# A change to a kernel

A Trainium2 kernel in Tile. Each change is traced through the code before it is run; then its result is given, and at the end why.

## The inputs

The reference program's inputs, by name, type and shape:

~~~text
L0_attn_x: float32 [2, 1024, 256]
L0_attn_Wq: float32 [256, 256]
L0_attn_Wk: float32 [256, 256]
L0_attn_Wv: float32 [256, 256]
L0_attn_Wp: float32 [256, 256]
L0_attn_bp: float32 [256]
L0_ffn_W_fc: float32 [1024, 256]
L0_ffn_W_proj: float32 [256, 1024]
L1_attn_wq_a: float32 [192, 256]
L1_attn_q_a_ln_w: float32 [192]
L1_attn_wq_b: float32 [3072, 192]
L1_attn_wkv_a: float32 [128, 256]
L1_attn_kv_a_ln_w: float32 [64]
L1_attn_wkv_b: float32 [4096, 64]
L1_attn_wo: float32 [256, 2048]
L1_ffn_w1: float32 [704, 256]
L1_ffn_w2: float32 [704, 256]
L1_ffn_w3: float32 [256, 704]
~~~

## The kernel

This version passes the check below. Parts that the changes do not touch are left out, as marked.

~~~python
from contextlib import ExitStack
import concourse.bass as bass
import concourse.tile as tile
from concourse import mybir
from concourse._compat import with_exitstack
from concourse.masks import make_identity
F32 = mybir.dt.float32
BF16 = mybir.dt.bfloat16
AF = mybir.ActivationFunctionType
ALU = mybir.AluOpType
AX = mybir.AxisListType
P = 128
B, S, E = 2, 1024, 256
NT = B * S // P
TB = S // P
KC = E // P
SC = 512
H0, D0 = 16, 16
HID0 = 1024
NH, NOPE, ROPE, VH = 16, 128, 64, 128
LQ, LKV = 192, 64
RC = LQ // 2
NPAIR = NH // 2
# ... lines 24 to 26 left out
QK_SCALE = (NOPE + ROPE) ** -0.5
MASKED = -3.0e38
@with_exitstack
def two_layers(ctx: ExitStack, tc: tile.TileContext, a: dict, out: bass.AP):
# ... lines 31 to 33 left out
    const = ctx.enter_context(tc.tile_pool(name="const", bufs=1))
    small = ctx.enter_context(tc.tile_pool(name="small", bufs=8))
    main = ctx.enter_context(tc.tile_pool(name="main", bufs=1))
    dram1 = ctx.enter_context(tc.tile_pool(name="dram1", bufs=1, space=bass.MemoryType.DRAM))
    x1 = dram1.tile([B * S, E], F32, tag="x1", name="x1")
    x1_d = x1.rearrange("(n p) e -> p n e", p=P)
    x_sb = main.tile([P, NT, E], F32, tag="x", name="x_sb")
    for g in range(4):
        nc.sync.dma_start(x_sb[:, 4 * g : 4 * g + 4, :], x_d[:, 4 * g : 4 * g + 4, :])
    ident = const.tile([P, P], F32, tag="ident", name="ident")
    make_identity(nc, ident)
    maskz = const.tile([P, SC], BF16, tag="maskz", name="maskz")
# ... lines 46 to 50 left out
    zeros = const.tile([P, 1], BF16, tag="zeros", name="zeros")
    nc.gpsimd.memset(zeros, 0.0)
    ones = const.tile([P, P], F32, tag="ones", name="ones")
    nc.gpsimd.memset(ones, 1.0)
    eps = {}
    for key, v in (("ln", 1e-5), ("rms0", 1.1920929e-07), ("rms1", 1e-6)):
        eps[key] = const.tile([P, 1], F32, tag=f"eps_{key}", name=f"eps_{key}")
        nc.gpsimd.memset(eps[key], v)
    turn = [0]
    def copy_out(dst, src, scale=None):
        turn[0] += 1
        if turn[0] % 2:
            if scale is None:
                nc.vector.tensor_copy(dst, src)
            else:
                nc.vector.tensor_scalar(dst, src, scale, None, ALU.mult)
        else:
            nc.scalar.activation(dst, src, AF.Copy, scale=1.0 if scale is None else scale)
    with ExitStack() as scope:
        l0 = scope.enter_context(tc.tile_pool(name="l0", bufs=1))
        l0t = scope.enter_context(tc.tile_pool(name="l0t", bufs=2))
        ps0 = scope.enter_context(tc.tile_pool(name="ps0", bufs=1, space=bass.MemoryType.PSUM))
        dram = scope.enter_context(tc.tile_pool(name="dram0", bufs=1, space=bass.MemoryType.DRAM))
        NG = 4 * B
        GC = 4 * D0
        def ps_pair():
            return ps0.tile([P, 2, SC], F32, tag="s", name="ps_s", bufs=2)
        def ps_bank():
            return ps0.tile([P, SC], F32, tag="m", name="ps_m", bufs=3)
        def temp(name):
            return l0t.tile([P, SC], F32, tag="temp", name=name, bufs=7)
        wqkv = main.tile([P, 8 * E], F32, tag="wC", name="wqkv")
        wqkv = wqkv[:, : 6 * E].rearrange("p (i c e) -> p i c e", i=3, c=KC)
        for i, key in ((1, "wk"), (0, "wq"), (2, "wv")):
            nc.scalar.dma_start(wqkv[:, i], a[key])
        wfc = main.tile([P, KC, HID0], F32, tag="wA", name="wfc")
        nc.gpsimd.dma_start(wfc, a["wfc"])
        wpr = main.tile([P, HID0 // P, E], F32, tag="wB", name="wpr")
        nc.gpsimd.dma_start(wpr, a["wpr"])
        wp = l0.tile([P, KC, E], F32, tag="wp", name="wp")
        nc.gpsimd.dma_start(wp, a["wp"])
        bp = l0.tile([P, E], F32, tag="bp", name="bp")
        nc.gpsimd.dma_start(bp, a["bp"])
        half1 = l0.tile([P, P], BF16, tag="half1", name="half1")
# ... lines 95 to 97 left out
        both = l0.tile([P, 2, H0, GC], F32, tag="stage", name="stage")
        stage = [both[:, 0], both[:, 1], both[:, 1]]
        for i in range(2):
            nc.gpsimd.memset(stage[i], float(i))
        both = l0.tile([P, 2, TB, P], F32, tag="nmx", name="nmx")
        nc.gpsimd.memset(both, 0.0)
        nmx = [both[:, 0], both[:, 1]]
        xnT = [main.tile([P, KC, S], F32, tag=f"xnT{b}", name=f"xnT0_{b}") for b in range(B)]
        mv = l0.tile([P, NT, 2], F32, tag="ln_mv", name="ln_mv")
        rstd = l0.tile([P, NT], F32, tag="ln_rstd", name="ln_rstd")
        def ln_stats(g):
            for n in range(4 * g, 4 * g + 4):
                st = small.tile([P, 6], F32, tag="ln_st", name="ln_st")
                nc.vector.bn_stats(st, x_sb[:, n, :])
                nc.vector.bn_aggr(mv[:, n, :], st)
            r = rstd[:, 4 * g : 4 * g + 4]
            nc.scalar.activation(r, mv[:, 4 * g : 4 * g + 4, 1], AF.Sqrt, bias=eps["ln"])
        def ln_rstd(g):
            r = rstd[:, 4 * g : 4 * g + 4]
            nc.vector.reciprocal(r, r)
        def ln_turn(xnT, n):
            pt = ps_bank()
            xn = temp("xn")
            for k in range(2):
                nc.vector.tensor_scalar(
                    xn[:, k * E : (k + 1) * E], x_sb[:, n + k, :], mv[:, n + k, 0:1],
                    rstd[:, n + k : n + k + 1], ALU.subtract, ALU.mult,
                )
                for kc in range(KC):
                    nc.tensor.transpose(
                        pt[:, (2 * kc + k) * P : (2 * kc + k + 1) * P],
                        xn[:, k * E + kc * P : k * E + (kc + 1) * P], ident,
                    )
            at = (n % TB) * P
            nc.scalar.copy(
                xnT[n // TB][:, :, at : at + 2 * P], pt.rearrange("p (c t) -> p c t", c=KC)
            )
        def ternary(w):
            t = {}
            def begin():
                t["wb"] = l0t.tile([P, SC], BF16, tag="q_wb", name="q_wb", bufs=1)
                nc.scalar.copy(t["wb"], w)
                t["ab"] = l0t.tile([P, SC], BF16, tag="q_ab", name="q_ab", bufs=1)
                nc.scalar.activation(t["ab"], t["wb"], AF.Abs)
            def scale():
                tot = ps_bank()
                nc.tensor.matmul(tot, half1, t["ab"], start=True, stop=True)
                t["sc"] = l0t.tile([P, SC], BF16, tag="q_sc", name="q_sc", bufs=1)
                nc.vector.tensor_scalar(t["sc"], tot, 1.0 / 64, 1e-8, ALU.mult, ALU.max)
                t["th"] = temp("q_th")
                nc.gpsimd.tensor_scalar(t["th"], t["sc"], 0.5 + 1.0 / 512, None, ALU.mult)
            def pick():
                pos = temp("q_pos")
                nc.vector.tensor_tensor(pos, t["wb"], t["th"], ALU.is_gt)
                neg = temp("q_neg")
                nc.vector.scalar_tensor_tensor(neg, t["th"], -1.0, t["wb"], ALU.mult, ALU.is_gt)
                nc.gpsimd.tensor_tensor(pos, pos, neg, ALU.subtract)
                nc.gpsimd.tensor_tensor(pos, pos, t["sc"], ALU.mult)
                nc.gpsimd.tensor_tensor(pos, pos, w, ALU.subtract)
                nc.gpsimd.tensor_tensor(w, w, pos, ALU.add)
            return begin, scale, pick
        rows, pend = {}, {}
        def project(b, i, m, n=None):
            if (b, i, m) not in pend:
                pend[b, i, m] = ps_pair()
            pw = pend[b, i, m]
            for k in range(2) if n is None else (n,):
                for kc in range(KC):
                    nc.tensor.matmul(
                        pw[:, k, :], wqkv[:, i, kc, m * P : (m + 1) * P],
                        xnT[b][:, kc, k * SC : (k + 1) * SC], start=(kc == 0), stop=(kc == KC - 1),
                    )
        def project_done(b, i, m):
            pw = pend.pop((b, i, m)).rearrange("p n s -> p (n s)")
            proj = l0t.tile([P, S], F32, tag="four", name=f"proj{i}_{b}_{m}", bufs=4)
            if m:
                nc.scalar.activation(proj, pw, AF.Copy, scale=0.25 if i == 0 else 1.0)
            elif i == 0:
                nc.vector.tensor_scalar(proj, pw, 0.25, None, ALU.mult)
            else:
                nc.vector.tensor_copy(proj, pw)
            if m == 0:
                rows[b, i] = dram.tile([2 * P, S], F32, tag=f"rows{b}{i}", name=f"rows{b}{i}")
            nc.sync.dma_start(rows[b, i][m * P : (m + 1) * P, :], proj)
        heads, values = {}, {}
        def gather(g, i):
            b, h4 = divmod(g, 4)
            st = stage[i]
            src = rows[b, i].rearrange("(j d) t -> d j t", d=D0)
            for c in range(4):
                at = 256 * c + GC * h4
                nc.sync.dma_start(st[32 * c : 32 * c + D0], src[:, :, at : at + GC])
            t = l0t.tile([P, S], F32, tag=f"head{i}", name=f"head{i}_{g}", bufs=1 if i == 2 else 3)
            to, fro = t.rearrange("p (t j) -> p t j", j=H0), st.rearrange("p j t -> p t j")
            if g == 0 and i == 1:
                nc.vector.tensor_copy(to, fro)
            else:
                nc.gpsimd.tensor_copy(to, fro)
            heads[g, i] = t
        def turn_values(g, half):
            if half == 0:
                values[g] = l0t.tile([P, TB, P], F32, tag="v", name=f"v_{g}")
            vT = heads[g, 2]
            pt = ps_bank()
            for j in range(4):
                nc.tensor.transpose(
                    pt[:, j * P : (j + 1) * P], vT[:, (4 * half + j) * P : (4 * half + j + 1) * P], ident
                )
            nc.scalar.copy(
                values[g][:, 4 * half : 4 * half + 4, :].rearrange("p j d -> p (j d)"), pt
            )
        def quad(t, c, rows=32):
            return t[32 * c : 32 * c + rows]
        MAXIMA = [(3, 0), (2, 0), (1, 0), (0, 0)] + [(i, 0) for i in range(4, 8)] + [
            (i, SC) for i in (7, 6, 5, 4)
        ]
        WEIGHTS = [(0, j) for j in range(4)] + [(1, j) for j in range(8)]
        WIDTH = [512, 384, 256, 128] + [512] * 4 + [512, 384, 256, 128]
        def maxima(g, n, pair):
            i, k0 = MAXIMA[n]
            w = WIDTH[n]
            k, q = heads[g, 1], heads[g, 0]
            tiles = []
            for c in pair:
                t = ps_bank()
                nc.tensor.matmul(
                    t[:, :w], quad(q, c, D0)[:, i * P : (i + 1) * P], quad(k, c, D0)[:, k0 : k0 + w],
                    start=True, stop=True, tile_position=(32 * c, 0),
                )
                tiles.append(t)
            def reduce():
                for c, t in zip(pair, tiles):
                    dst = nmx[g % 2][:, i, 32 * c + D0 : 32 * c + D0 + 1]
                    if k0 + w == (i + 1) * P:
                        junk = temp("junk")
                        nc.vector.tensor_tensor_reduce(
                            junk[:, :w], t[:, :w], maskz[:, SC - w :], -1.0, dst if k0 else 3.0e38,
                            ALU.add, ALU.min, dst,
                        )
                    else:
                        nc.vector.tensor_reduce(dst, t[:, :w], AX.X, ALU.max, negate=True)
            return reduce
        def finish(g, half):
            q = heads[g, 0][:, half * SC : (half + 1) * SC]
            pt = ps_bank()
            for i in range(4):
                nc.tensor.transpose(pt[:, i * P : (i + 1) * P], nmx[g % 2][:, 4 * half + i, :], ident)
            nc.vector.tensor_tensor(q, q, pt, ALU.add)
        held, box = {}, {}
        ctx_n = l0.tile([P, TB, E], F32, tag="ctx_n", name="ctx_n")
        def scores(g, n, pair):
            iq, j = WEIGHTS[n]
            k, q = heads[g, 1], heads[g, 0]
            w = WIDTH[n]
            at = (4 * iq + 4) * P - w
            if (g, n) not in held:
                held[g, n] = l0t.tile([P, 4, SC], F32, tag="p", name="p", bufs=3)
            p = held[g, n]
            t = ps_pair()
            for c in pair:
                nc.tensor.matmul(
                    t[:, c % 2, :w], quad(k, c, D0 + 1)[:, j * P : (j + 1) * P],
                    quad(q, c, D0 + 1)[:, at : at + w],
                    start=True, stop=True, tile_position=(32 * c, 0),
                )
            def weights():
                nc.scalar.activation(p[:, pair[0] : pair[0] + 2, :w], t[:, :, :w], AF.Exp)
                if j >= 4 * iq:
                    nc.gpsimd.affine_select(
                        out=p[:, pair[0] : pair[0] + 2, :P], in_=p[:, pair[0] : pair[0] + 2, :P],
                        compare_op=ALU.is_ge, fill=0.0, base=0,
                        pattern=[[0, 2], [1, P]], channel_multiplier=-1,
                    )
            return weights
        def product(g, n, part):
            iq, j = WEIGHTS[n]
            w = WIDTH[n]
            cut = w // 2 if w > 256 and j else w
            lo, hi = {0: (0, cut), 1: (cut, w), None: (0, w)}[part]
            if lo == hi:
                return
            p = held[g, n]
            if j == 0 and lo == 0:
                box["o"] = ps0.tile([P, SC], F32, tag="o", name="ps_o")
            for c in range(4):
                nc.tensor.matmul(
                    quad(box["o"], c)[:, SC - w + lo : SC - w + hi],
                    values[g][:, j, 32 * c : 32 * c + 32], p[:, c, lo:hi],
                    start=(j == 0), stop=(j == 4 * iq + 3), tile_position=(0, 32 * c),
                )
        def take(g, iq):
            box["oT", g, iq] = temp("oT")
            nc.scalar.copy(box["oT", g, iq], box["o"])
        def close(g, iq):
# ... lines 292 to 297 left out
            rinv = l0t.tile([P, 4, 4], F32, tag="rinv0", name="rinv0")
            nc.vector.reciprocal(rinv, got[:, :, :, D0])
            to = ctx_n[:, 4 * iq : 4 * iq + 4, :].rearrange("p i (c h d) -> p i c h d", c=4, h=4)
            nc.vector.tensor_tensor(
                to[:, :, :, h4, :], got[:, :, :, :D0],
                rinv.unsqueeze(3).to_broadcast([P, 4, 4, D0]), ALU.mult,
            )
        def project_out(b, i):
            pt = ps_bank()
            for m in range(2):
                nc.tensor.transpose(
                    pt[:, m * P : (m + 1) * P], ctx_n[:, i, m * P : (m + 1) * P], ident
                )
            ctxT = l0t.tile([P, 2, P], F32, tag="ctxT", name="ctxT")
            nc.scalar.copy(ctxT.rearrange("p m t -> p (m t)"), pt[:, : 2 * P])
            def rest():
                po = ps_bank()
                for m in range(2):
                    nc.tensor.matmul(
                        po[:, :E], ctxT[:, m, :], wp[:, m, :], start=(m == 0), stop=(m == 1)
                    )
                xt = x_sb[:, b * TB + i, :]
                nc.vector.tensor_tensor(xt, xt, po[:, :E], ALU.add)
            return rest
        NH0 = HID0 // P
        def ffn(n):
            f = {}
            def up(hc):
                if hc == 0:
                    f["acc"] = l0t.tile([P, SC], F32, tag="acc", name="acc")
                if hc % 2 == 0:
                    f["h", hc // 2] = l0t.tile([P, 2, SC], F32, tag="four", name="hT", bufs=4)
                ph = ps_bank()
                for kc in range(KC):
                    nc.tensor.matmul(
                        ph, wfc[:, kc, hc * P : (hc + 1) * P],
                        xnT[n // 2][:, kc, (n % 2) * SC : (n % 2 + 1) * SC],
                        start=(kc == 0), stop=(kc == KC - 1),
                    )
                h = f["h", hc // 2][:, hc % 2, :]
                r = temp("relu")
                nc.scalar.activation(r, ph, AF.Relu)
                nc.vector.tensor_tensor(h, r, r, ALU.mult)
                if hc == 0:
                    nc.gpsimd.tensor_tensor(f["acc"], h, h, ALU.mult)
                else:
                    sq = temp("sq")
                    nc.gpsimd.tensor_tensor(sq, h, h, ALU.mult)
                    nc.gpsimd.tensor_tensor(f["acc"], f["acc"], sq, ALU.add)
            def stat():
                pr = ps_bank()
                for t in range(4):
                    nc.tensor.matmul(
                        pr[:, t : t + 1], f["acc"][:, t * P : (t + 1) * P], ones[:, 0:1],
                        start=True, stop=True,
                    )
                f["rn"] = small.tile([P, 4], F32, tag="rn", name="rn")
                nc.scalar.activation(f["rn"], pr[:, 0:4], AF.Sqrt, bias=eps["rms0"], scale=1.0 / HID0)
                nc.vector.reciprocal(f["rn"], f["rn"])
            def down(t):
                po = ps_bank()
                for hc in range(NH0):
                    nc.tensor.matmul(
# ... lines 361 to 363 left out
                if t == 0:
                    stat()
                xt = x_sb[:, 4 * n + t, :]
                nc.vector.scalar_tensor_tensor(
                    xt, po[:, :E], f["rn"][:, t : t + 1], xt, ALU.mult, ALU.add
                )
            return [(1.7, lambda hc=hc: up(hc)) for hc in range(NH0)] + [
                (3.4, lambda t=t: down(t)) for t in range(4)
            ]
        fill = [x for n in range(B * S // SC) for x in ffn(n)]
        weight_steps = []
        for w in [wfc[:, c, h * SC : (h + 1) * SC] for h in range(2) for c in range(KC)] + [
            wpr[:, 2 * c : 2 * c + 2, :].rearrange("p c e -> p (c e)") for c in range(4)
        ]:
            weight_steps += ternary(w)
        xnT1, w1t, st = [], {}, {}
        ssq = l0.tile([P, NT], F32, tag="ssq", name="ssq")
        ssk = l0.tile([P, NT], F32, tag="ssk", name="ssk")
        kT = main.tile([P, B * S], F32, tag="kT", name="kT")
        def load1(key):
            if key in ("w1", "w2"):
                w1t[key] = l0.tile([P, 2048], F32, tag={"w1": "stage", "w2": "nmx"}[key], name=key)[
                    :, : KC * HID1P
                ].rearrange("p (c h) -> p c h", c=KC)
                nc.sync.dma_start(w1t[key], a[key])
            elif key == "w3":
                for i in range(2):
                    t = l0t.tile([P, S], F32, tag="head1", name=f"w3_{i}", bufs=3)
                    w1t[key, i] = t[:, : 3 * E].rearrange("p (c e) -> p c e", c=3)
                    nc.sync.dma_start(w1t[key, i], a[key][:, 3 * i : 3 * i + 3, :])
            else:
                t = l0t.tile([P, S], F32, tag="head2", name="wa", bufs=1)
                w1t[key] = t[:, : KC * 320].rearrange("p (c e) -> p c e", c=KC)
                nc.sync.dma_start(w1t[key], a[key])
                for k, shape in (("lnq", [RC, 2]), ("lnkv", [P, LKV])):
                    w1t[k] = l0.tile(shape, F32, tag=k, name=k)
                    nc.sync.dma_start(w1t[k], a[k])
                for k in ("cosk", "sink"):
                    w1t[k] = l0.tile([P, TB, 32], F32, tag=k, name=k)
                    nc.sync.dma_start(w1t[k], a[k])
        def ternary1(key):
# ... lines 405 to 410 left out
            tot = small.tile([P, len(parts)], F32, tag="tot", name="tot")
# ... lines 412 to 418 left out
            th = small.tile([P, 3], F32, tag="th", name="th")
# ... lines 420 to 431 left out
        def ffn1(n):
            f = {}
            def up(hc):
                if hc % 2 == 0:
                    f[hc // 2] = l0t.tile([P, 2, SC], F32, tag="four", name="hid", bufs=4)
                pw = []
                pair = ps_pair() if n >= 2 else None
                for i, key in enumerate(("w1", "w2")):
                    t = pair[:, i, :] if n >= 2 else ps_bank()
                    for kc in range(KC):
                        nc.tensor.matmul(
                            t, w1t[key][:, kc, hc * P : (hc + 1) * P],
                            xnT1[n // 2][:, kc, (n % 2) * SC : (n % 2 + 1) * SC],
                            start=(kc == 0), stop=(kc == KC - 1),
                        )
                    pw.append(t)
                sg = temp("sg")
                nc.scalar.activation(sg, pw[0], AF.Sigmoid)
                nc.vector.tensor_tensor(f[hc // 2][:, hc % 2, :], sg, pw[1], ALU.mult)
            def down(t):
                po = ps_bank()
                for hc in range(HC1):
                    nc.tensor.matmul(
                        po[:, :E], f[hc // 2][:, hc % 2, t * P : (t + 1) * P],
                        w1t["w3", hc // 3][:, hc % 3, :],
                        start=(hc == 0), stop=(hc == HC1 - 1),
                    )
                xt = x_sb[:, 4 * n + t, :]
                nc.vector.tensor_tensor(xt, xt, po[:, :E], ALU.add)
                if t == 3:
                    nc.sync.dma_start(x1_d[:, 4 * n : 4 * n + 4, :], x_sb[:, 4 * n : 4 * n + 4, :])
            return [(3.4, lambda hc=hc: up(hc)) for hc in range(HC1)] + [
                (2.6, lambda t=t: down(t)) for t in range(4)
            ]
        def down1(n):
            b = n // TB
            if n % TB == 0:
                st["qa", b] = l0t.tile([P, 4, SC], F32, tag="p", name="qa", bufs=3).rearrange(
                    "p c s -> p (c s)"
                )[:, : TB * LQ].rearrange("p (n r) -> p n r", n=TB)
                st["ckv", b] = l0t.tile([P, TB, P], F32, tag="v", name="ckv")
# ... lines 473 to 501 left out
        def keys1(b):
            ckv = st["ckv", b]
            kv = l0t.tile([P, SC], F32, tag="acc", name="kv").rearrange("p (n d) -> p n d", n=TB)
# ... lines 505 to 523 left out
        def turn_keys(b, n):
            pt = ps_bank()
            for k in range(4):
                nc.tensor.transpose(pt[:, k * P : (k + 1) * P], st["ckv", b][:, n + k, :], ident)
            copy_out(kT[:, b * S + n * P : b * S + (n + 4) * P], pt)
        qnT = {}
        def queries1(b, c, n):
            if b not in qnT:
                qnT[b] = main.tile([RC, 2, S], F32, tag=f"xnT{b}", name=f"qnT{b}")
            pt = ps_bank()
            for k in range(4):
                nc.tensor.transpose(
                    pt[:RC, k * P : (k + 1) * P], st["qa", b][:, n + k, c * RC : (c + 1) * RC], ident
                )
            nc.vector.tensor_scalar(
                qnT[b][:, c, n * P : (n + 4) * P], pt[:RC, :], w1t["lnq"][:, c : c + 1], None, ALU.mult
            )
        folded = {}
        def fold_load(p):
            if p == 0:
                folded["wm"] = main.tile([RC, 2, NPAIR, P], F32, tag="wA", name="wm")
                folded["wvo"] = main.tile([P, NPAIR, E], F32, tag="wB", name="wvo")
                folded["wo"] = l0.tile([P, 4, 2, E], F32, tag="ctx_n", name="fold_wo")
            t0 = l0t.tile([P, S], F32, tag="head0", name="fold0", bufs=3)
            t, at = {}, 0
            for key, width in (("wbn", LQ), ("wka", LKV), ("wva", LKV)):
                t[key] = t0[:, at : at + 2 * width].rearrange("p (h r) -> p h r", h=2)
                at += 2 * width
            t["wo"] = folded["wo"][:, p % 4]
            for key in ("wbn", "wka", "wva", "wo"):
                nc.sync.dma_start(t[key], a[key][:, 2 * p : 2 * p + 2, :])
            folded[p] = t
        def fold(p):
            if p + 2 < NPAIR:
                fold_load(p + 2)
            t = folded[p]
            pm = ps_bank()
            for c in range(2):
                for hh in range(2):
                    at = c * P + hh * LKV
                    nc.tensor.matmul(
                        pm[:RC, at : at + LKV], t["wbn"][:, hh, c * RC : (c + 1) * RC],
                        t["wka"][:, hh, :], start=True, stop=True,
                    )
            copy_out(folded["wm"][:, :, p, :], pm[:RC, : 2 * P].rearrange("p (c h) -> p c h", c=2))
            pv = ps_bank()
            for hh in range(2):
                nc.tensor.matmul(
                    pv[hh * LKV : (hh + 1) * LKV, :E], t["wva"][:, hh, :], t["wo"][:, hh, :],
                    start=True, stop=True,
                )
            copy_out(folded["wvo"][:, p, :], pv[:, :E])
        with tc.manual_schedule():
            ln_stats(0)
            ln_stats(1)
            ln_rstd(0)
            ln_turn(xnT, 0)
            ln_turn(xnT, 2)
            project(0, 1, 0, 0)
            project(0, 1, 1, 0)
            ln_rstd(1)
            ln_turn(xnT, 4)
            ln_turn(xnT, 6)
            for m in range(2):
                project(0, 1, m, 1)
                project_done(0, 1, m)
            for m in range(2):
                project(0, 0, m)
                project_done(0, 0, m)
            gather(0, 1)
            gather(0, 0)
            ln_stats(2)
            ln_stats(3)
            ln_rstd(2)
            ln_turn(xnT, 8)
            ln_turn(xnT, 10)
            for m in range(2):
                project(0, 2, m)
                project_done(0, 2, m)
            gather(0, 2)
            ln_rstd(3)
            ln_turn(xnT, 12)
            ln_turn(xnT, 14)
            gather(1, 1)
            gather(1, 0)
            todo = [(1, i, m) for i in (1, 0, 2) for m in range(2)]
            for k in todo[:2]:
                project(*k)
                project_done(*k)
            rest, credit = None, 0.0
            for g in range(-1, NG + 1):
                this, nxt = 0 <= g < NG, g + 1 < NG
                for n in range(12 if g < NG else 2):
                    k = 12 * g + n - 2
                    pv = (lambda part: product(k // 12, k % 12, part)) if 0 <= k < 12 * NG else None
                    more = False
                    if this:
                        if g < NG - 1:
                            credit += (1.45 if g else 1.15) * (0.5 + WIDTH[n] / 768)
                        elif n == 5:
                            fill, credit = fill + ffn1(0) + ffn1(1), 0.0
                        elif n > 5:
                            credit += 3.4
                        more = bool(fill) and credit > 0.5 * fill[0][0]
                    if g == -1:
                        for pair in ((0, 1), (2, 3)):
                            maxima(0, n, pair)()
                    elif nxt:
                        for part, (a_, b_) in enumerate((((0, 1), (2, 3)), ((2, 3), (0, 1)))):
                            after = [maxima(g + 1, n, a_), scores(g, n, b_)]
                            for f in after:
                                f()
                            if pv and not more:
                                pv(part)
                            elif pv and part == 0:
                                pv(None)
                    else:
                        if this:
                            after = [scores(g, n, pair) for pair in ((2, 3), (0, 1))]
                            for f in after:
                                f()
                        pv(None)
                    if k >= 0 and k % 12 in (3, 11):
                        take(k // 12, (k % 12) // 8)
                    if more:
                        cost, f = fill.pop(0)
                        credit -= cost
                        f()
                    if rest is not None:
                        rest()
                        rest = None
                    if g == -1:
                        if n % 2 == 0 and len(todo) > 2:
                            k_ = todo.pop(2)
                            project(*k_)
                            project_done(*k_)
                        for t in range(NT * n // 12, NT * (n + 1) // 12):
                            nc.gpsimd.tensor_tensor(x_sb[:, t, :], x_sb[:, t, :], bp, ALU.add)
                    if g <= 0:
                        weight_steps.pop(0)()
                    if this and n == 0 and g + 2 < NG:
                        gather(g + 2, 1)
                        gather(g + 2, 0)
                    if this and n == 1:
                        finish(g, 1)
                    if nxt and n == 6:
                        finish(g + 1, 0)
                    if nxt and n in (8, 10):
                        turn_values(g + 1, (n - 8) // 2)
                    if n == 11 and g + 2 < NG:
                        gather(g + 2, 2)
                    if this and n == 6:
                        close(g, 0)
                    if 0 < g < NG and n == 2:
                        close(g - 1, 1)
                    if g == 4 and n in (3, 4, 5, 7, 8, 9, 10):
                        at = {3: 0, 4: 1, 5: 2, 7: 4, 8: 5, 9: 6, 10: 7}[n]
                        rest = project_out(0, at)
                        if n == 5:
                            rest()
                            rest = project_out(0, 3)
                    if g == 1 and n == 0:
                        wpe = main.tile([RC, 2, NPAIR, P], F32, tag="wC", name="wpe")
                        nc.sync.dma_start(wpe, a["wpe"])
                    if g == NG - 2:
                        if n == 1:
                            load1("w1")
                        if n == 2:
                            ln_stats(0)
                        if n == 4:
                            ln_stats(1)
                        if n == 5:
                            ln_rstd(0)
                            ln_rstd(1)
                            xnT1.append(main.tile([P, KC, S], F32, tag="xnT0", name="xnT1_0"))
                        if n in (6, 7, 9, 10):
                            ln_turn(xnT1, {6: 0, 7: 2, 9: 4, 10: 6}[n])
                        if n == 11:
                            load1("wa")
                            load1("w3")
                    if g == NG - 1:
                        if n == 1:
                            load1("w2")
# ... lines 707 to 710 left out
                        if n == 6:
                            ternary1("w3")
            close(NG - 1, 1)
            side = [lambda n=n: down1(n) for n in range(TB)]
            for i in range(TB):
                f = project_out(B - 1, i)
                if rest is not None:
                    rest()
                rest = f
                (fill if fill and i % 2 == 0 else [(0, side.pop(0))]).pop(0)[1]()
                if i == 4:
                    ln_stats(2)
                if i == 5:
                    ln_rstd(2)
                    xnT1.append(main.tile([P, KC, S], F32, tag="xnT1", name="xnT1_1"))
                if i == 6:
                    ln_turn(xnT1, 8)
                if i == 7:
                    ln_turn(xnT1, 10)
            rest()
            ln_stats(3)
            side += [norms1, lambda: keys1(0)]
            side.insert(2, lambda: ln_rstd(3))
            side.insert(3, lambda: ln_turn(xnT1, 12))
            side.insert(4, lambda: ln_turn(xnT1, 14))
            while fill:
                fill.pop(0)[1]()
                if side:
                    side.pop(0)()
            fill = ffn1(2) + ffn1(3)
            side += [lambda p=p: fold_load(p) for p in range(2)]
            side += [lambda c=c, n=n: queries1(0, c, n) for n in (0, 4) for c in range(2)]
            side += [lambda n=n: down1(n) for n in range(TB, NT)]
            side += [lambda n=n: turn_keys(0, n) for n in (0, 4)]
            side += [lambda: norms1(1), lambda: keys1(1)]
            side += [lambda p=p: fold(p) for p in range(NPAIR)]
            side += [lambda n=n: turn_keys(1, n) for n in (0, 4)]
            k = len(fill)
            while fill:
                fill.pop(0)[1]()
                for _ in range(-(-len(side) // k)):
                    if side:
                        side.pop(0)()
                k -= 1
            for n in (0, 4):
                for c in range(2):
                    queries1(1, c, n)
            vrep = main.tile([P, B * S // 32, LKV], F32, tag="x", name="vrep")
            for b in range(B):
                for q in range(4):
                    for c in range(4):
                        nc.sync.dma_start(
                            vrep[32 * c : 32 * c + 32, 32 * b : 32 * b + 32].rearrange(
                                "p (n q) d -> p n q d", q=4
                            )[:, :, q, :],
                            st["kv", b][32 * q : 32 * q + 32],
                        )
    with ExitStack() as scope:
        att = scope.enter_context(tc.tile_pool(name="att1", bufs=2))
        ps = scope.enter_context(tc.tile_pool(name="ps1", bufs=2, space=bass.MemoryType.PSUM))
        NH2 = NH // 2
        QP = NPAIR // 2
        def bank(tag):
            return ps.tile([P, SC], F32, tag=tag, name=f"ps_{tag}")
        blocks = [(b, i) for b in range(B) for i in reversed(range(TB))]
        qc, xt_in = {}, {}
        def query_half(b, i, g):
            tok = slice(i * P, (i + 1) * P)
            box = {}
            def begin():
                if g == 0:
                    qc[b, i] = att.tile([P, 2, 2, QP, P], F32, tag="qc", name="qc")
                    for key in ("cosq", "sinq"):
                        box[key] = att.tile([P, P], F32, tag=key, name=key)
                        dma = nc.scalar if (b, i) == blocks[0] else nc.sync
                        dma.dma_start(box[key], a[key][:, i * P : (i + 1) * P])
                    qc[b, i, "trig"] = box
                box.update(qc[b, i, "trig"])
            def project(key, w):
                def f(r):
                    if r == 0:
                        box[key] = bank("t")
                    for c in range(2):
                        nc.tensor.matmul(
                            box[key][:, r * P : (r + 1) * P], w[:, c, QP * g + r, :], qnT[b][:, c, tok],
                            start=(c == 0), stop=(c == 1),
                        )
                return [lambda r=r: f(r) for r in range(QP)]
            def rotate():
                pw = box["pe"]
                cos, sin = (box[k].unsqueeze(1).to_broadcast([P, QP, P]) for k in ("cosq", "sinq"))
                t1 = att.tile([P, QP, P], F32, tag="t1", name="t1", bufs=1)
                nc.vector.tensor_tensor(t1, cos, pw.rearrange("p (r t) -> p r t", t=P), ALU.mult)
                t2 = att.tile([P, QP, P], F32, tag="t2", name="t2", bufs=1)
                for lo, hi in ((0, 64), (64, 0)):
                    nc.scalar.copy(t2[lo : lo + 64].rearrange("p r t -> p (r t)"), pw[hi : hi + 64])
                nc.gpsimd.tensor_tensor(t2, t2, sin, ALU.mult)
                for hh in range(2):
                    for x in range(2):
                        at = 64 * x + 32 * hh
                        nc.gpsimd.tensor_tensor(
                            qc[b, i][64 + 32 * x : 96 + 32 * x, g, hh], t1[at : at + 32],
                            t2[at : at + 32], ALU.add,
                        )
            def latent():
                for hh in range(2):
                    nc.scalar.copy(
                        qc[b, i][0:64, g, hh].rearrange("p r t -> p (r t)"),
                        box["lat"][64 * hh : 64 * hh + 64],
                    )
            return begin, project("pe", wpe), rotate, project("lat", folded["wm"]), latent
        class Step:
            pass
        def new_step(b, i, g):
            s = Step()
            s.b, s.i, s.g = b, i, g
            s.nsb = 4 * (i + 1)
            s.pT = att.tile([P, 4 * TB, NH2, 32], F32, tag="pT", name="pT")
            s.rsum = att.tile([P, NH2], F32, tag="rsum", name="rsum")
            return s
        def scores(s, h, n0):
            w = P * (s.i + 1)
            n1 = min(n0 + SC, w)
            if n0 == 0:
                s.p = att.tile([P, S], F32, tag="p", name="p", bufs=4)
                s.nmax = None
            sc = bank("s")
            nc.tensor.matmul(
                sc[:, : n1 - n0], qc[s.b, s.i][:, s.g, h // QP, h % QP, :],
                kT[:, s.b * S + n0 : s.b * S + n1], start=True, stop=True,
            )
            nmax = small.tile([P, 1], F32, tag="nmax", name="nmax")
            mask = maskz[:, SC - (n1 - n0) :] if n1 == w else zeros.to_broadcast([P, n1 - n0])
            nc.vector.tensor_tensor_reduce(
                s.p[:, n0:n1], sc[:, : n1 - n0], mask, -1.0, 3.0e38 if n0 == 0 else s.nmax,
                ALU.add, ALU.min, nmax,
            )
            s.nmax = nmax
            if n1 == w:
                p, rsum = s.p, s.rsum[:, h : h + 1]
                nc.scalar.activation(
                    p[:, :w], p[:, :w], AF.Exp, bias=nmax, scale=-1.0, accum_out=rsum
                )
        def turn_over(s, h, p):
            nc.vector.transpose(s.pT[:, : s.nsb, h, :], p[:, : 32 * s.nsb])
        def inverse(s):
            rinv = att.tile([P, NH2], F32, tag="rinv", name="rinv")
            nc.vector.reciprocal(rinv, s.rsum)
            rb = att.tile([P, QP, 2, 64], F32, tag="rb", name="rb")
            nc.gpsimd.tensor_copy(
                rb, rinv.rearrange("p (h r) -> p r h", h=2).unsqueeze(3).to_broadcast([P, QP, 2, 64])
            )
            s.rb = rb
        def inverse_T(s):
            pr = bank("t")
            for r in range(QP):
                nc.tensor.transpose(
                    pr[:, r * P : (r + 1) * P], s.rb[:, r].rearrange("p h d -> p (h d)"), ident
                )
            s.rT = att.tile([P, SC], F32, tag="rT", name="rT")
            nc.scalar.copy(s.rT, pr)
        def product(s, sb):
            if sb == 0:
                s.o = ps.tile([P, 4, SC], F32, tag="o", name="ps_o", bufs=1)
            for hh in range(2):
                for c in range(4):
                    nc.tensor.matmul(
                        s.o[64 * hh : 64 * hh + 64, c, : QP * 32],
                        vrep[32 * c : 32 * c + 32, s.b * 32 + sb, :],
                        s.pT[32 * c : 32 * c + 32, sb, QP * hh : QP * hh + QP, :],
                        start=(sb == 0), stop=(sb == s.nsb - 1), tile_position=(32 * c, 64 * hh),
                    )
        def normalize(s):
            s.xT = att.tile([P, QP, P], F32, tag="xT", name="xT", bufs=3)
            nc.vector.tensor_tensor(
                s.xT.rearrange("p r (c y) -> p r c y", c=4),
                s.o[:, :, : QP * 32].rearrange("p c (r y) -> p r c y", r=QP),
                s.rT.rearrange("p (r c y) -> p r c y", r=QP, c=4), ALU.mult,
            )
        def output(s0, s1):
            n = s0.b * TB + s0.i
            box = {}
            def f(r):
                if r == 0:
                    box["o"] = bank("t")
                    box["x"] = att.tile([P, E], F32, tag="xin", name="xin")
                    nc.sync.dma_start(box["x"], x1_d[:, n, :])
                nc.tensor.matmul(
                    box["o"][:, :E], (s0, s1)[r // QP].xT[:, r % QP, :], folded["wvo"][:, r, :],
                    start=(r == 0), stop=(r == NPAIR - 1),
                )
            def done():
                nc.vector.tensor_tensor(box["x"], box["x"], box["o"][:, :E], ALU.add)
                nc.sync.dma_start(out_d[:, n, :], box["x"])
# ... lines 905 to 955 left out
def _layout(i):
# ... lines 957 to 959 left out
    def rows_first(w):
        return w.reshape(-1, P, w.shape[1]).transpose(1, 0, 2)
    for key in ("q", "k", "v"):
        a[f"w{key}"] = rows_first(i[f"L0_attn_W{key}"].T)
    a["wp"] = rows_first(i["L0_attn_Wp"].T)
    a["bp"] = np.tile(i["L0_attn_bp"], (P, 1))
# ... lines 966 to 978 left out
    a["lnkv"] = np.tile(i["L1_attn_kv_a_ln_w"], (P, 1))
    for key in ("w1", "w2"):
# ... lines 981 to 993 left out
def kernel(**inputs):
# ... lines 995 to 998 left out
    for name, v in _layout(inputs).items():
        arrays[f"in_{name}"] = v
        args[name] = nc.dram_tensor(
            f"in_{name}", v.shape, mybir.dt.from_np(v.dtype), kind="ExternalInput"
        ).ap()
    out = nc.dram_tensor("out", (B, S, E), F32, kind="ExternalOutput").ap()
# ... lines 1005 to 1009 left out
~~~

## The check

Each version is built for the chip and then run in the instruction-level simulator with its race detector on. The run must end, and the outputs must be finite and agree with the reference within bounds. A version can fail by a data race, a semaphore race, a deadlock, NaN or inf, wrong values, a read of memory that it has not written, or a refusal by the build. The simulator fills memory that was never written with NaN and refuses most reads of bytes that still belong to an earlier tile. Tile gives a tile its slot at its first write; tiles of one tag take their slots in the order in which the code first writes them, while other ready work may be reordered; a deadlock over slots is found when the kernel is built.

## Change 1, to the kernel above

~~~diff
--- before.py
+++ after.py
@@ -159,41 +159,52 @@
         rows, pend = {}, {}
         def project(b, i, m, n=None):
             if (b, i, m) not in pend:
-                pend[b, i, m] = ps_pair()
+                if b:
+                    pend[b, i, m] = [ps_bank() for k in range(2)]
+                else:
+                    pair = ps_pair()
+                    pend[b, i, m] = [pair[:, k, :] for k in range(2)]
             pw = pend[b, i, m]
             for k in range(2) if n is None else (n,):
                 for kc in range(KC):
                     nc.tensor.matmul(
-                        pw[:, k, :], wqkv[:, i, kc, m * P : (m + 1) * P],
+                        pw[k], wqkv[:, i, kc, m * P : (m + 1) * P],
                         xnT[b][:, kc, k * SC : (k + 1) * SC], start=(kc == 0), stop=(kc == KC - 1),
                     )
         def project_done(b, i, m):
-            pw = pend.pop((b, i, m)).rearrange("p n s -> p (n s)")
+            pw = pend.pop((b, i, m))
             proj = l0t.tile([P, S], F32, tag="four", name=f"proj{i}_{b}_{m}", bufs=4)
-            if m:
-                nc.scalar.activation(proj, pw, AF.Copy, scale=0.25 if i == 0 else 1.0)
-            elif i == 0:
-                nc.vector.tensor_scalar(proj, pw, 0.25, None, ALU.mult)
-            else:
-                nc.vector.tensor_copy(proj, pw)
+            for k in range(2):
+                half = proj[:, k * SC : (k + 1) * SC]
+                if b or k:
+                    nc.scalar.activation(half, pw[k], AF.Copy, scale=0.25 if i == 0 else 1.0)
+                elif i == 0:
+                    nc.vector.tensor_scalar(half, pw[k], 0.25, None, ALU.mult)
+                else:
+                    nc.vector.tensor_copy(half, pw[k])
             if m == 0:
                 rows[b, i] = dram.tile([2 * P, S], F32, tag=f"rows{b}{i}", name=f"rows{b}{i}")
             nc.sync.dma_start(rows[b, i][m * P : (m + 1) * P, :], proj)
         heads, values = {}, {}
-        def gather(g, i):
+        def fetch(g, i):
             b, h4 = divmod(g, 4)
-            st = stage[i]
             src = rows[b, i].rearrange("(j d) t -> d j t", d=D0)
             for c in range(4):
                 at = 256 * c + GC * h4
-                nc.sync.dma_start(st[32 * c : 32 * c + D0], src[:, :, at : at + GC])
+                nc.sync.dma_start(stage[i][32 * c : 32 * c + D0], src[:, :, at : at + GC])
+        def permute(g, i):
             t = l0t.tile([P, S], F32, tag=f"head{i}", name=f"head{i}_{g}", bufs=1 if i == 2 else 3)
-            to, fro = t.rearrange("p (t j) -> p t j", j=H0), st.rearrange("p j t -> p t j")
+            to, fro = t.rearrange("p (t j) -> p t j", j=H0), stage[i].rearrange("p j t -> p t j")
             if g == 0 and i == 1:
                 nc.vector.tensor_copy(to, fro)
+            elif g == 0 and i == 0:
+                nc.scalar.copy(to, fro)
             else:
                 nc.gpsimd.tensor_copy(to, fro)
             heads[g, i] = t
+        def gather(g, i):
+            fetch(g, i)
+            permute(g, i)
         def turn_values(g, half):
             if half == 0:
                 values[g] = l0t.tile([P, TB, P], F32, tag="v", name=f"v_{g}")
@@ -218,8 +229,9 @@
             w = WIDTH[n]
             k, q = heads[g, 1], heads[g, 0]
             tiles = []
+            two = ps_pair() if g == 0 else None
             for c in pair:
-                t = ps_bank()
+                t = ps_bank() if g else two[:, c % 2, :]
                 nc.tensor.matmul(
                     t[:, :w], quad(q, c, D0)[:, i * P : (i + 1) * P], quad(k, c, D0)[:, k0 : k0 + w],
                     start=True, stop=True, tile_position=(32 * c, 0),
@@ -337,7 +349,7 @@
                 h = f["h", hc // 2][:, hc % 2, :]
                 r = temp("relu")
                 nc.scalar.activation(r, ph, AF.Relu)
-                nc.vector.tensor_tensor(h, r, r, ALU.mult)
+                nc.scalar.activation(h, r, AF.Square)
                 if hc == 0:
                     nc.gpsimd.tensor_tensor(f["acc"], h, h, ALU.mult)
                 else:
@@ -573,43 +585,46 @@
                     start=True, stop=True,
                 )
             copy_out(folded["wvo"][:, p, :], pv[:, :E])
+        trig = main.tile([P, 2, P], F32, tag="trig", name="trig")
+        def step():
+            if weight_steps:
+                weight_steps.pop(0)()
         with tc.manual_schedule():
             ln_stats(0)
-            ln_stats(1)
             ln_rstd(0)
             ln_turn(xnT, 0)
             ln_turn(xnT, 2)
             project(0, 1, 0, 0)
             project(0, 1, 1, 0)
+            ln_stats(1)
             ln_rstd(1)
             ln_turn(xnT, 4)
             ln_turn(xnT, 6)
             for m in range(2):
                 project(0, 1, m, 1)
                 project_done(0, 1, m)
+            fetch(0, 1)
             for m in range(2):
                 project(0, 0, m)
                 project_done(0, 0, m)
-            gather(0, 1)
-            gather(0, 0)
+            fetch(0, 0)
+            step()
             ln_stats(2)
-            ln_stats(3)
             ln_rstd(2)
             ln_turn(xnT, 8)
+            step()
             ln_turn(xnT, 10)
             for m in range(2):
                 project(0, 2, m)
                 project_done(0, 2, m)
+            step()
+            permute(0, 1)
+            permute(0, 0)
             gather(0, 2)
+            step()
+            ln_stats(3)
             ln_rstd(3)
-            ln_turn(xnT, 12)
-            ln_turn(xnT, 14)
-            gather(1, 1)
-            gather(1, 0)
             todo = [(1, i, m) for i in (1, 0, 2) for m in range(2)]
-            for k in todo[:2]:
-                project(*k)
-                project_done(*k)
             rest, credit = None, 0.0
             for g in range(-1, NG + 1):
                 this, nxt = 0 <= g < NG, g + 1 < NG
@@ -617,17 +632,19 @@
                     k = 12 * g + n - 2
                     pv = (lambda part: product(k // 12, k % 12, part)) if 0 <= k < 12 * NG else None
                     more = False
-                    if this:
-                        if g < NG - 1:
-                            credit += (1.45 if g else 1.15) * (0.5 + WIDTH[n] / 768)
+                    if g == -1:
+                        more = n % 2 == 1
+                    elif this:
+                        if g < NG - 1 or n < 5:
+                            credit += 1.15
                         elif n == 5:
                             fill, credit = fill + ffn1(0) + ffn1(1), 0.0
-                        elif n > 5:
+                        else:
                             credit += 3.4
                         more = bool(fill) and credit > 0.5 * fill[0][0]
                     if g == -1:
-                        for pair in ((0, 1), (2, 3)):
-                            maxima(0, n, pair)()
+                        for f in [maxima(0, n, pair) for pair in ((0, 1), (2, 3))]:
+                            f()
                     elif nxt:
                         for part, (a_, b_) in enumerate((((0, 1), (2, 3)), ((2, 3), (0, 1)))):
                             after = [maxima(g + 1, n, a_), scores(g, n, b_)]
@@ -647,20 +664,29 @@
                         take(k // 12, (k % 12) // 8)
                     if more:
                         cost, f = fill.pop(0)
-                        credit -= cost
+                        credit -= cost if this else 0.0
                         f()
                     if rest is not None:
                         rest()
                         rest = None
                     if g == -1:
-                        if n % 2 == 0 and len(todo) > 2:
-                            k_ = todo.pop(2)
+                        if n % 2 == 0:
+                            k_ = todo.pop(0)
                             project(*k_)
                             project_done(*k_)
-                        for t in range(NT * n // 12, NT * (n + 1) // 12):
-                            nc.gpsimd.tensor_tensor(x_sb[:, t, :], x_sb[:, t, :], bp, ALU.add)
-                    if g <= 0:
-                        weight_steps.pop(0)()
+                        if n < 2:
+                            ln_turn(xnT, 12 + 2 * n)
+                        if n == 2:
+                            gather(1, 1)
+                        if n == 4:
+                            gather(1, 0)
+                    if weight_steps:
+                        step()
+                        if g == -1 and n >= 6:
+                            step()
+                    if this and n in (4, 9):
+                        t = 2 * g + (n == 9)
+                        nc.gpsimd.tensor_tensor(x_sb[:, t, :], x_sb[:, t, :], bp, ALU.add)
                     if this and n == 0 and g + 2 < NG:
                         gather(g + 2, 1)
                         gather(g + 2, 0)
@@ -685,6 +711,8 @@
                     if g == 1 and n == 0:
                         wpe = main.tile([RC, 2, NPAIR, P], F32, tag="wC", name="wpe")
                         nc.sync.dma_start(wpe, a["wpe"])
+                        for k_, key in enumerate(("cosq", "sinq")):
+                            nc.sync.dma_start(trig[:, k_], a[key][:, (TB - 1) * P :])
                     if g == NG - 2:
                         if n == 1:
                             load1("w1")
@@ -752,9 +780,8 @@
                     if side:
                         side.pop(0)()
                 k -= 1
-            for n in (0, 4):
-                for c in range(2):
-                    queries1(1, c, n)
+                if k == 4:
+                    side += [lambda c=c, n=n: queries1(1, c, n) for n in (0, 4) for c in range(2)]
             vrep = main.tile([P, B * S // 32, LKV], F32, tag="x", name="vrep")
             for b in range(B):
                 for q in range(4):
@@ -780,10 +807,12 @@
             def begin():
                 if g == 0:
                     qc[b, i] = att.tile([P, 2, 2, QP, P], F32, tag="qc", name="qc")
-                    for key in ("cosq", "sinq"):
-                        box[key] = att.tile([P, P], F32, tag=key, name=key)
-                        dma = nc.scalar if (b, i) == blocks[0] else nc.sync
-                        dma.dma_start(box[key], a[key][:, i * P : (i + 1) * P])
+                    for k, key in enumerate(("cosq", "sinq")):
+                        if (b, i) == blocks[0]:
+                            box[key] = trig[:, k]
+                        else:
+                            box[key] = att.tile([P, P], F32, tag=key, name=key)
+                            nc.sync.dma_start(box[key], a[key][:, i * P : (i + 1) * P])
                     qc[b, i, "trig"] = box
                 box.update(qc[b, i, "trig"])
             def project(key, w):
~~~

### Trace

1. Hunks in order.
- `project`: batch 1 takes two `ps_bank()` tiles (tag `m`, bufs 3); batch 0 keeps `ps_pair()` (tag `s`, bufs 2).
- `project_done`: evacuation per 512-column half.
- `gather` split into `fetch` (DMA into `stage[i]`) and `permute`; ScalarE copy for g=0, i=0.
- `maxima`: g=0 uses one `ps_pair()` per pair.
- `up`: `h` by ScalarE `AF.Square`.
- New tile `trig` [P,2,P] F32 in `main`; helper `step()`.
- Prologue reordered; `ln_turn(xnT, 12)` and `ln_turn(xnT, 14)` move into the g=-1 loop; all six batch-1 projections move there.
- `more` at g=-1; new `credit` rule; both `maxima` matmul pairs issue before their reduces.
- `bp` add moves to g=0..7, n=4 and 9; `weight_steps` are consumed earlier.
- `trig` DMA at g=1, n=0; `queries1(1, ...)` joins `side` at k==4; `begin` reads `trig`.

2. Who writes `xnT[1]` before its first read? `ln_turn(xnT, n)` writes `xnT[n // TB][:, :, at : at + 2 * P]` with `at = (n % TB) * P`, TB=8.
- n=8: columns 0..255. n=10: 256..511. Both run in the prologue.
- n=12: 512..767. n=14: 768..1023. Both are now under `if n < 2: ln_turn(xnT, 12 + 2 * n)`.

3. Run g=-1, n=0. `k = -14`, so `pv` is None; `more = 0 % 2 == 1` is False. `maxima(0, 0, ...)` runs. Then the block `if g == -1:` runs in its written order.
- `if n % 2 == 0:` pops `todo.pop(0)` = (1, 1, 0) and calls `project(1, 1, 0)` with `n=None`, so k runs over 0 and 1.
- For k=1 the moving operand is `xnT[1][:, kc, 512:1024]`.
- `ln_turn(xnT, 12)` stands after it in the same trip; `ln_turn(xnT, 14)` comes at n=1.

Does an earlier line write those columns? The passing version had `ln_turn(xnT, 12)` and `ln_turn(xnT, 14)` ahead of `for k in todo[:2]: project(*k)`; the diff deletes both from the prologue. The prologue ends with `ln_stats(3)` and `ln_rstd(3)`, which write only `mv` and `rstd`.

4. Could scheduling put the writes first? Dependencies come from the order in which the code issues accesses. The matmul reads columns 512..1023 ahead of the `nc.scalar.copy` in `ln_turn`, so the pair is read-then-write and the copy waits for the matmul. `xnT0_1` is the first tile of tag `xnT1` in `main`, and it got its slot at `ln_turn(xnT, 8)`, so those bytes have no earlier owner. The k=1 matmuls of (1,1,0) read 2 × 512 columns of never-written SBUF, on every schedule.

5. Where would it go next? `pw[1]` is copied to `proj[:, 512:1024]` and DMA'd to `rows[1, 1][0:128]`. `fetch(4, 1)` at g=2, n=0 reads columns `256 * c + GC * h4`; c=2 and 3 give 512 and 768. These become keys of group 4, so NaN would follow downstream. The unwritten read comes first.
The later trips are clean: (1,1,1) at n=2, (1,0,0) at n=4 and (1,2,1) at n=10 all follow both `ln_turn` calls. Six even values of n pop six entries, so `todo` never runs dry.

6. `stage` aliasing: `stage[1]` and `stage[2]` are both `both[:, 1]`. Prologue order: `fetch(0, 1)` into stage[1], `fetch(0, 0)` into stage[0], `permute(0, 1)`, `permute(0, 0)`, then `gather(0, 2)`. The value fetch comes after `permute(0, 1)` has read stage[1]. `gather(1, 1)` at n=2 follows `permute(0, 2)`. `gather(1, 2)` at n=11 follows `permute(1, 1)`. The ScalarE copy is F32 SBUF to SBUF, which is legal.

7. `weight_steps`: 8 weights × 3 = 24 steps. Steps 0..11 cover `wfc` (h0c0, h0c1, h1c0, h1c1); steps 12..23 cover `wpr`.
- The prologue runs 0..3.
- n=0..5 run 4..9, so h0c1 is complete at n=1 and h1c0 at n=4.
- n=6 runs 10 and 11; n=7..11 run 12..21; g=0 runs 22 and 23 at n=0 and 1.
- The second `step()` guards an empty list.

8. Do `fill` items read `wfc` before it is quantized? At g=-1, n = 1,3,5,7,9,11 run `up(0)`..`up(5)`, each before that trip's `step()`. `up(0)` at n=1 reads `wfc[:, kc, 0:128]` for kc=0 and 1. h0c1 is steps 3 (begin), 4 (scale, n=0) and 5 (pick, n=1, after `f()`). So `up(0)` reads `wfc[:, 1, 0:128]` ahead of `pick`: DMA-written but unquantized data, finite and wrong. `up(4)` at n=9 needs h=1, done at n=6. This is a second fault, one trip later than step 4.
`down(0)` follows `up(6)` and `up(7)`. With credit 1.15 per trip: n=0 1.15 pops (-0.55); n=1 0.6 no; n=2 1.75 pops (0.05); n=3 1.2 no (threshold 1.7); n=4 2.35 pops. `wpr` is complete since n=1. The matmul lines of `down` are left out.

9. PSUM. `ps0` holds `s` 2×2 banks, `m` 3 and `o` 1, total 8, unchanged. In `maxima` for g=0, pairs (0,1) and (2,3) each take one `s` slot before any reduce: two tiles, two slots, both released by their reduces. `pend` is empty by then. `two[:, c % 2, :]` is 2 KiB, so each row tile writes its own bank; the Trainium skill, "PSUM — Partial Sum Buffer", forbids different row tiles in one bank at the same time. Batch-1 `project` holds two `m` slots of three and `project_done` follows at once. In `project_done` for b=0, VectorE reads bank k=0 and ScalarE bank k=1, which are different banks.

10. Tag `four`, bufs 4: `hT` tiles 0..2 open at n=1, 5, 9 and stay live until `down`. `proj` tiles at n=6, 8, 10 need one more slot each in turn: three plus one equals four. The last `proj` is freed by its DMA before `hT` 3 at g=0, n=0. With free slots handed out at first write, no cycle forms.

11. `bp` add: `t = 2 * g + (n == 9)` covers 0..15 once each. Batch-0 `ln_stats(0)` at g=6, n=2 needs tiles 0..3 (added by g=1); `ln_stats(1)` needs 4..7 (by g=3). Tiles 8..15 are added by g=7, n=9, before the second `ln_stats(2)`. The first-layer `ln_turn` reads end at g=-1, n=1, before any add.

12. `trig`: written at g=1 with columns `(TB - 1) * P :`; `blocks[0]` is (0, 7), which matches. It adds 1 KiB per partition; the total cannot be formed with the omitted lines. `Square` takes F32 SBUF in and out on ScalarE, legal.

13. `queries1(1, ...)` is appended at k==4 behind everything in `side`, and `norms1(1)` has already been issued by then. The ceiling division empties `side` by k=1. It writes tag `xnT1`, still read by `up` of `ffn1(3)`; with four items left only the `down` calls remain, so the last `up` has been issued.

14. Ranking. First and certain: `project(1, 1, 0)` at g=-1, n=0 reads `xnT[1][:, :, 512:1024]` ahead of `ln_turn(xnT, 12)` and `ln_turn(xnT, 14)`. Second: `up(0)` on unquantized `wfc`. A build refusal over space or slots is possible but not shown by the printed lines. The forecast is a failure by a read of never-written memory, with NaN as the way it could surface instead.

Verdict before the run: it reads memory that it has not written, or goes out of bounds (chance of passing: 3 in 100).

### Result

The version read memory that it had not written, or went out of bounds.

~~~text
RuntimeError: Attempt to read data for sbuf tensor xnT0_1_125 (id: 23) accessed memory that's uninitialized
~~~

## Trying a fix

Steps 3 and 4 found this: `xnT0_1` is `xnT[1]`, whose columns 512 to 1023 `project(1, 1, 0)` reads at g=-1, n=0, before `ln_turn(xnT, 12)` and `ln_turn(xnT, 14)` write them. Step 8's slip, `up(0)` reading `wfc` before pick step 5, is mended too.

~~~diff
--- before.py
+++ after.py
@@ -625,4 +625,5 @@
             ln_stats(3)
             ln_rstd(3)
+            step()
             todo = [(1, i, m) for i in (1, 0, 2) for m in range(2)]
             rest, credit = None, 0.0
@@ -671,10 +672,11 @@
                         rest = None
                     if g == -1:
+                        if n == 0:
+                            ln_turn(xnT, 12)
+                            ln_turn(xnT, 14)
                         if n % 2 == 0:
                             k_ = todo.pop(0)
                             project(*k_)
                             project_done(*k_)
-                        if n < 2:
-                            ln_turn(xnT, 12 + 2 * n)
                         if n == 2:
                             gather(1, 1)
~~~

Both turns now precede the first batch-1 projection, so all 1024 columns of `xnT[1]` are written. Five prologue steps run 0 to 4 and n=0 runs 5, so `up(0)` at n=1 reads finished weights; step 23 falls at g=0, n=0, before `down(0)`. The patch adds no tile kind. The 1 KiB of `trig` and slot order in the left-out lines remain the risks, since the first run stopped before either result was shown. Chance of passing: 85 in 100.

The patched version passed the check.

The pass confirms that the two turns before `project(*k_)` cure the unwritten read; the patched version was not run on a chip. It gives up only the spread of the turns over two trips. The added `step()` also puts `pick` ahead of `up(0)`, but no run tested that hunk alone. The forecast's "stopped before either result was shown" is false: the simulator had started, so the build had accepted space and slots.

## Why change 1 failed

The rule, from the code and the check: Tile keeps a read and a write of the same bytes in the order in which the code issues them, so a read issued before its writer sees what the bytes held before, and here nothing had written them. The original kernel was protected because both turns stood ahead of `for k in todo[:2]`. A chip would be harmed too (not run): `rows[1, 1]` rows 0..127, columns 512..1023, would come from stale SBUF and are never recomputed.

The trace in hindsight. Steps 3 and 4 decided it, by the right cause. One detail of step 1 is false: only the two projections of `todo[:2]` move into the g=-1 loop, since the other four already ran there. Step 3's "write only `mv` and `rstd`" is also not exact: `ln_stats` writes the scratch tile `ln_st` too, which does not touch `xnT[1]`. Step 8's order holds for the failing version; the patched version changes it. The first result already settles step 14's doubt about the build, which accepted space and slots, and the read was refused before NaN surfaced. Step 8's `down` part and step 12's space total rested on left-out lines; step 13's order in `side` is printed, but the body of `norms1` and parts of `down1` and `keys1` are not. Step 10's slot argument rested on builder behaviour, borne out by the build.

To carry over. When the calls that fill a tile piece by piece move from a prologue into a loop, list the columns written before the first reader in issue order, including order within the trip, and compare them with the full range that reader takes.
